# A change to a kernel

A Trainium2 kernel in raw Bass. Each change is traced through the code before it is run; then its result is given, and at the end why.

## The inputs

The reference program's inputs, by name, type and shape:

~~~text
L0_attn_a_hidden_states: float32 [4, 256, 512]
L0_attn_a_w_attn: float32 [512, 1536]
L0_attn_a_b_attn: float32 [1536]
L0_attn_a_w_proj: float32 [512, 512]
L0_attn_a_b_proj: float32 [512]
L0_attn_b_w_gate: float32 [1376, 512]
L0_attn_b_w_up: float32 [1376, 512]
L0_attn_b_w_down: float32 [512, 1376]
L0_ffn_gate_w: float32 [513, 3]
L0_ffn_gate_b: float32 [3]
L0_ffn_w1: float32 [3, 512, 512]
L0_ffn_b1: float32 [3, 512]
L0_ffn_w2: float32 [3, 512, 512]
L0_ffn_b2: float32 [3, 512]
~~~

## The kernel

This version passes the check below. Parts that the changes do not touch are left out, as marked.

~~~python
from contextlib import ExitStack
import numpy as np
import concourse.bass as bass
from concourse import mybir
F32 = mybir.dt.float32
BF16 = mybir.dt.bfloat16
U16 = mybir.dt.uint16
I32 = mybir.dt.int32
ALU = mybir.AluOpType
ACT = mybir.ActivationFunctionType
AX = mybir.AxisListType
P = 128
NEG = -1.0e30
EPS = 1e-5
TERMS = [(0, 0), (0, 1), (1, 0), (1, 1), (0, 2), (2, 0)]
BIAS_PARTS = 4
MAX_PARTS = 3
class Step:
    def __init__(self, var, mul, add):
        self.var, self.mul, self.add = var, mul, add
    def index(self):
        return self.var * self.mul + self.add
class Signal:
    def __init__(self, sem, per, credit=0):
        self.sem, self.per, self.credit = sem, per, credit
        self.waited = Signal.waits
    def count(self, step, k):
        if isinstance(step, Step):
            return step.var * (step.mul * self.per) + (step.add * self.per + k + self.credit)
        return step * self.per + (k + self.credit)
def need(eng, signal, step, k):
    if isinstance(step, int) and signal.count(step, k) <= 0:
        return
    eng.wait_ge(signal.sem, signal.count(step, k))
def need_apart(eng, signal, step, k):
    need(eng, signal, step, k)
    if not isinstance(step, int):
        eng.sem_inc(signal.waited, 1)
def shift(step, n):
    return Step(step.var, step.mul, step.add + n) if isinstance(step, Step) else step + n
class NormSignals:
    def __init__(self, sig, name):
        self.stat = sig(name + "_stat", 2)
        self.rstd = sig(name + "_rstd", 2)
        self.rows = sig(name + "_rows", 1)
class RouteSignals:
    def __init__(self, sig, name, E):
        self.logit = sig(name + "_logit", E, credit=1)
        self.mag = sig(name + "_mag", 1, credit=1)
        self.sums = sig(name + "_sums", 1)
        self.shifted = sig(name + "_shifted", 1)
        self.exp = sig(name + "_exp", 1)
        self.rank = sig(name + "_rank", 1)
        self.spread = sig(name + "_spread", 1)
        self.chain = sig(name + "_chain", 0)
        self.coef = sig(name + "_coef", 1)
class FFNSignals:
    def __init__(self, sig, name, E):
        self.row = sig(name + "_row", 1)
        self.hT_ps = sig(name + "_hT_ps", 1)
        self.hT = sig(name + "_hT", 1)
        self.pre = sig(name + "_pre", 2)
        self.fun = sig(name + "_fun", 6)
        self.mix = sig(name + "_mix", 8)
        self.aT_ps = sig(name + "_aT_ps", 2)
        self.aT = sig(name + "_aT", 2)
        self.y_ps = sig(name + "_y_ps", 1)
        self.y_add = sig(name + "_y_add", 1, credit=1)
        self.b2_add = sig(name + "_b2_add", E)
class MLPSignals:
    def __init__(self, sig, picks, slow):
# ... lines 72 to 80 left out
        self.pick = sig("mlp_pick", picks)
# ... lines 82 to 87 left out
        self.y_add = sig("mlp_y_add", 1, credit=1)
def index(step):
    return step.index() if isinstance(step, Step) else step
def tile_step(b, j, tiles):
    return b * tiles + j if isinstance(b, int) else Step(b, tiles, j)
def alibi_slopes(n):
    base = 2 ** (-2 ** (-(np.log2(n) - 3)))
    return (base ** np.arange(1, n + 1, dtype=np.float32)).astype(np.float32)
def bf16_parts(a, n):
    out = []
    for _ in range(n):
        top = (a.astype(np.float32).view(np.uint32) & 0xFFFF0000).view(np.float32)
        out.append((top.view(np.uint32) >> 16).astype(np.uint16))
        a = a - top.astype(np.float64)
    return out
def alibi_rows(H, S):
    ramp = alibi_slopes(H).astype(np.float64)[:, None] * np.arange(S, dtype=np.float64)[None, :]
    one = np.full((H, S), 0x3F80, np.uint16)
    k_rows, q_rows = [], []
    for kp, qp in zip(bf16_parts(ramp, BIAS_PARTS), bf16_parts(-ramp, BIAS_PARTS)):
        k_rows += [kp, one]
        q_rows += [one, qp]
    k_rows += [one] * MAX_PARTS
    return np.stack(k_rows), np.stack(q_rows)
def build(nc, x_in, w_attn, b_attn, w_proj, b_proj, w_gate, w_up, w_down,
          gate_w, gate_b, w1_in, b1_in, w2_in, b2_in, k_alibi, q_alibi, out, stop=None):
    B, S, D = x_in.shape
    H = k_alibi.shape[1]
    HD = D // H
    KC = D // P
    T = B * S // P
    TB = S // P
    E = w1_in.shape[0]
    I = w_gate.shape[0]
    IC = (I + P - 1) // P
    G = 4
    NG = H // G
    HT = D // P
    H8 = P // HD
    TROWS = len(TERMS) * HD
    SROWS = TROWS + 2 * BIAS_PARTS
    MROWS = SROWS + MAX_PARTS
    SCALE = 1.0 / HD
    KEEP = I - I // 2
    BITS = 31
    PROBES, FIRST_GUESS, STEP, AIM = 4, 0.78, 0.0011, KEEP - 8
    VISION = int(S * 0.3)
    assert TB == 2 and D == 512
    with ExitStack() as ctx:
        def sem(name):
            return ctx.enter_context(nc.semaphore(name))
        def sig(name, per, credit=0):
            return Signal(sem(name), per, credit)
        at = [32 * ((nc.sbuf_base + 31) // 32)]
        def sb(name, shape, dt, offset=None):
            size = {F32: 4, I32: 4, BF16: 2, U16: 2}[dt]
            n = size
            for s in shape[1:]:
                n *= s
            if offset is None:
                offset = at[0]
                at[0] += 32 * ((n + 31) // 32)
                assert at[0] <= nc.sbuf_usable_end, (name, at[0])
            return nc.alloc_sbuf_tensor_at(name, shape, dt, offset=offset)
# ... lines 152 to 162 left out
        NBIAS = 3 * D + D + E * D
# ... lines 164 to 258 left out
        ps = ctx.enter_context(nc.psum_tensor("ps", [P, 8, 512], F32))
# ... lines 260 to 271 left out
        k_out = sig("k_out", TB)
        tr_ps = sig("tr_ps", 4)
        part1 = sig("part1", 4)
        res1 = sig("res1", 4)
# ... lines 276 to 279 left out
        GHALF = NG // 2
# ... lines 281 to 285 left out
        nmT_ok = sig("nmT_ok", 1)
# ... lines 287 to 297 left out
        x_add = sig("x_add", TB, credit=TB)
        norm2, norm3, norm4 = NormSignals(sig, "norm2"), NormSignals(sig, "norm3"), NormSignals(sig, "norm4")
        route1, route2 = RouteSignals(sig, "route1", E), RouteSignals(sig, "route2", E)
        ffn1, ffn2 = FFNSignals(sig, "ffn1", E), FFNSignals(sig, "ffn2", E)
        SLOW = 1 + 4 * BITS + 8
        PICKS = 1 + 3 * (PROBES - 1) + 10
        mlp = MLPSignals(sig, PICKS, SLOW)
# ... lines 305 to 307 left out
        cuts = nc.dram_tensor("cuts", (2, 3, D, S), BF16, kind="Internal").ap()
# ... lines 309 to 317 left out
        ROW_BANK, CHECK_BANK, PROD_BANK, Y_BANK = 6, 7, (6, 7, 6), 7
        block = ctx.enter_context(nc.Block())
        @block.sync
        def _(sp):
# ... lines 322 to 332 left out
            sp.dma_start(wproj[:, :, :], w_proj.rearrange("(c p) n -> p c n", p=P)).then_inc(wproj_in, 16)
            def gather(b, before):
                for side in range(2):
                    need(sp, part3, b, 2 * side + 2)
# ... lines 337 to 339 left out
                for half in range(2):
                    need(sp, sT_ps, before, (half + 1) * GHALF)
                    hs = slice(half * H // 2, (half + 1) * H // 2)
                    for side, stack in enumerate((qst, kst)):
                        for t, term in enumerate(TERMS):
# ... lines 345 to 347 left out
                            ).then_inc(scat[half].sem, 16)
            def maxima(b):
                need(sp, nmT_ok, b, 1)
                for m in range(MAX_PARTS):
                    sp.dma_start(qst[SROWS + m:SROWS + m + 1, :, :],
                                 nmaxT[m * H:(m + 1) * H, :]).then_inc(nm_in.sem, 16)
# ... lines 354 to 400 left out
        def _(pool):
            nc.gpsimd.memset(ident[:, :], 0.0).then_inc(ident_ok, 1)
            nc.gpsimd.memset(neg_half[:, :], -0.5).then_inc(ident_ok, 1)
            pool.wait_ge(ident_ok, 2)
            nc.gpsimd.affine_select(out=ident[:, :], in_=ident[:, :], compare_op=ALU.not_equal, fill=1.0,
                                    base=0, pattern=[[-1, P]], channel_multiplier=1).then_inc(ident_ok, 1)
            nc.gpsimd.memset(ones16[:, :], 1.0).then_inc(ident_ok, 1)
            def constants():
                nc.gpsimd.memset(maskS[:, :], 0.0).then_inc(consts, 1)
                nc.gpsimd.memset(maskT[:, :], 0.0).then_inc(consts, 1)
                nc.gpsimd.memset(vision[:, :], 1.0).then_inc(consts, 1)
                nc.gpsimd.memset(ones32[:, :], 1.0).then_inc(consts, 1)
                nc.gpsimd.memset(first_row[:, :], 1.0).then_inc(consts, 1)
                nc.gpsimd.memset(v_ones[:, :, :, HD:2 * HD], 1.0).then_inc(consts, 1)
                pool.wait_ge(ident_ok, 3)
                nc.gpsimd.tensor_copy(ident16[:, :], ident[:, :]).then_inc(consts, 1)
                pool.wait_ge(consts, 5)
                nc.gpsimd.affine_select(out=maskS[:, :], in_=maskS[:, :], compare_op=ALU.is_ge, fill=NEG,
                                        base=0, pattern=[[-1, P]], channel_multiplier=1).then_inc(consts, 1)
                nc.gpsimd.affine_select(out=maskT[:, :], in_=maskT[:, :], compare_op=ALU.is_ge, fill=NEG,
                                        base=0, pattern=[[1, P]], channel_multiplier=-1).then_inc(consts, 1)
                nc.gpsimd.affine_select(out=vision[:, :], in_=vision[:, :], compare_op=ALU.is_ge, fill=0.0,
                                        base=VISION - 1, pattern=[[0, P]], channel_multiplier=-1).then_inc(consts, 1)
                nc.gpsimd.affine_select(out=first_row[:, :], in_=first_row[:, :], compare_op=ALU.is_ge, fill=0.0,
                                        base=0, pattern=[[0, P]], channel_multiplier=-1).then_inc(consts, 1)
                pool.wait_ge(consts, 10)
                nc.gpsimd.tensor_tensor(text[:, :], ones32[:, :], vision[:, :], ALU.subtract).then_inc(consts, 1)
                for i in range(1 + 2 * 8):
                    nc.gpsimd.memset(numbers[:, i:i + 1], float(i)).then_inc(bits_set, 1)
                for i in range(BITS):
                    nc.gpsimd.memset(bits[:, i:i + 1], 1 << (BITS - 1 - i)).then_inc(bits_set, 1)
            def ln(b):
                need_apart(pool, stat, b, 2 * TB)
                nc.gpsimd.tensor_scalar(spread[:, :], moments[:, :, 1], EPS, None, ALU.add).then_inc(rstd_ok.sem, 1)
                need(pool, rstd_ok, b, 1)
                nc.gpsimd.tensor_tensor(rstd[:, :], spread[:, :], neg_half[:, :], ALU.pow).then_inc(rstd_ok.sem, 1)
            def cut(b):
                for f in range(4):
                    side, pair = f // 2, f % 2
                    need(pool, part2, b, f + 1)
                    r = resid[:, f % 2, :].rearrange("p (h t) -> p h t", h=2)
                    nc.gpsimd.tensor_tensor(parts[:, side, 2, 2 * pair:2 * pair + 2, :], r,
                                            parts[:, side, 1, 2 * pair:2 * pair + 2, :], ALU.subtract
                                            ).then_inc(part3.sem, 1)
            def values(b):
                need(pool, qv_out, b, 2 * TB)
                need_apart(pool, pv_ps, b - 1, NG)
                nc.gpsimd.tensor_copy(v_ones[:, :, :, 0:HD],
                                      v_stage[:, :, :].rearrange("p j (h d) -> p j h d", d=HD)).then_inc(v_copy.sem, 1)
            def norm(signals, step):
                need_apart(pool, signals.stat, step, 2)
                nc.gpsimd.tensor_scalar(ln_spread[:, :], ln_moments[:, 1:2], EPS, None,
                                        ALU.add).then_inc(signals.rstd.sem, 1)
                need(pool, signals.rstd, step, 1)
                nc.gpsimd.tensor_tensor(ln_rstd[:, :], ln_spread[:, :], neg_half[:, 0:1],
                                        ALU.pow).then_inc(signals.rstd.sem, 1)
            ln(0)
            constants()
            cut(0)
            values(0)
            with pool.Fori(0, B - 1) as b:
                ln(b + 1)
                cut(b + 1)
                values(b + 1)
                for j in range(TB):
                    norm(norm2, tile_step(b, j, TB))
            for j in range(TB):
                norm(norm2, tile_step(B - 1, j, TB))
            if stop == 0:
                return
            def take_row(ffn, n, i, before):
                need(pool, before.rows, n, 1)
                need_apart(pool, ffn.hT_ps, shift(n, -2), 1)
                nc.gpsimd.tensor_copy(h_cur[:, i, :], h_all[:, index(n), :]).then_inc(ffn.row.sem, 1)
            def ffn_pool(ffn, before, after):
                for n in range(2):
                    take_row(ffn, n, n, before)
                with pool.Fori(0, T // 2 - 1) as b:
                    for i in range(2):
                        take_row(ffn, Step(b, 2, 2 + i), i, before)
                        if after is not None:
                            norm(after, Step(b, 2, i))
                if after is not None:
                    for n in range(T - 2, T):
                        norm(after, n)
            ffn_pool(ffn1, norm2, norm3)
            if stop == 1:
# ... lines 488 to 500 left out
        def _(act):
# ... lines 502 to 511 left out
            def project(b):
                for j in range(TB):
                    need(act, hT_ps, b, j + 1)
                    nc.scalar.copy(actT[:, :, j * P:(j + 1) * P],
                                   work[j].rearrange("p (c t) -> p c t", c=KC)).then_inc(hT_ok.sem, 1)
                for j in range(TB):
                    need(act, qkv_ps, b, 3 * j + 1)
                    nc.scalar.mul(qk_tok[:, j, 0:D], work[j % 2], SCALE).then_inc(qv_out.sem, 1)
                    need(act, qkv_ps, b, 3 * j + 3)
                    nc.scalar.copy(v_stage[:, j, :], work[j % 2]).then_inc(qv_out.sem, 1)
            def maxima(b):
                need(act, nmT_ps, b, 1)
                nc.scalar.copy(nmaxT[0:MAX_PARTS * H, :],
                               work[0].bitcast(BF16)[0:MAX_PARTS * H, 0:S]).then_inc(nmT_ok.sem, 1)
            def cut(b):
                for f in range(4):
                    side, pair = f // 2, f % 2
                    need(act, tr_ps, b, f + 1)
                    nc.scalar.copy(parts[:, side, 0, 2 * pair:2 * pair + 2, :],
                                   work[f % 2].rearrange("p (h t) -> p h t", h=2)).then_inc(part1.sem, 1)
                    if f >= 1:
                        second_part(b, f - 1)
                second_part(b, 3)
            def second_part(b, f):
                side, pair = f // 2, f % 2
                need(act, res1, b, f + 1)
                nc.scalar.copy(parts[:, side, 1, 2 * pair:2 * pair + 2, :],
                               resid[:, f % 2, :].rearrange("p (h t) -> p h t", h=2)).then_inc(part2.sem, 1)
            def attend(b):
                for g in range(NG):
                    need(act, sT_ps, b, g + 1)
                    if g >= 2:
                        need(act, pv_ps, b, g - 1)
                    nc.scalar.activation(probsT[:, g % 2, :].rearrange("p (k n) -> p k n", k=3), slot[g % 2],
                                         ACT.Exp).then_inc(exp_ok.sem, 1)
                for j in range(TB):
                    need(act, oT_ps, b, j + 1)
                    nc.scalar.copy(actT[:, :, j * P:(j + 1) * P],
                                   work[j].rearrange("p (c t) -> p c t", c=KC)).then_inc(oT_ok.sem, 1)
                for j in range(TB):
                    magnitudes(norm2, route1, tile_step(b, j, TB))
            def magnitudes(norm, route, step):
                need(act, norm.rows, step, 1)
                t = index(step)
                need(act, route.mag, shift(step, -1), 1)
                nc.scalar.activation(abs_junk[:, :], h_all[:, t, :], ACT.Abs,
                                     accum_out=abs_sum[:, bass.ds(t, 1)]).then_inc(route.mag.sem, 1)
            project(0)
            cut(0)
            with act.Fori(0, B - 1) as b:
                project(b + 1)
                maxima(b)
                cut(b + 1)
                attend(b)
            maxima(B - 1)
            attend(B - 1)
            if stop == 0:
                return
            def route_act(route):
                need(act, route.shifted, 0, 1)
                nc.scalar.activation(tiny[:, 10, :], tiny[:, 0, :], ACT.Exp).then_inc(route.exp.sem, 1)
            def functions(ffn, n, i, s):
                need(act, ffn.pre, n, s + 1)
                need(act, ffn.mix, shift(n, -1), 4 * (s + 1))
                x = ps[:, 2 * i + s, :]
                nc.scalar.activation(funs[:, s, 0, :], x, ACT.Tanh).then_inc(ffn.fun.sem, 1)
                nc.scalar.activation(funs[:, s, 1, :], x, ACT.Gelu).then_inc(ffn.fun.sem, 1)
                nc.scalar.activation(funs[:, s, 2, :], x, ACT.Tanh, scale=0.5).then_inc(ffn.fun.sem, 1)
# ... lines 580 to 593 left out
            def ffn_act(ffn):
                ffn_act_step(ffn, 0, 0, False, True, False)
                ffn_act_step(ffn, 1, 1, False, True, True)
                with act.Fori(0, T // 2 - 1) as b:
                    for i in range(2):
                        ffn_act_step(ffn, Step(b, 2, 2 + i), i, True, True, True)
                ffn_act_step(ffn, T, 0, True, False, True)
                ffn_act_step(ffn, T + 1, 1, True, False, False)
# ... lines 602 to 605 left out
            def rows_of(u):
                return min(P, I - u % IC * P)
# ... lines 608 to 616 left out
            def gate_act(n, i):
                need(act, mlp.hT_ps, n, 1)
                nc.scalar.copy(hT[:, i, :, :], ps[:, ROW_BANK, :].rearrange("p (c t) -> p c t", c=KC)
                               ).then_inc(mlp.hT.sem, 1)
            def sizes(n):
                need(act, mlp.gate, n, 1)
                need(act, mlp.prod, shift(n, -1), 3)
                need(act, mlp.slow, shift(n, -1), SLOW)
                nc.scalar.activation(mlp_s[:, :], gate_ps, ACT.Silu).then_inc(mlp.silu.sem, 1)
                need(act, mlp.silu, n, 1)
                nc.scalar.activation(mlp_size[:, :], mlp_s[:, :], ACT.Abs,
                                     accum_out=size_sum[:, :]).then_inc(mlp.size.sem, 1)
# ... lines 629 to 660 left out
        def _(dve):
            def ln(b, first):
                for j in range(TB):
                    x = x_sb[:, b * TB + j, :]
                    nc.vector.bn_stats(stats[:, j, :], x).then_inc(stat.sem, 1)
                need_apart(dve, stat, b, TB)
                for j in range(TB):
                    nc.vector.bn_aggr(moments[:, j, :], stats[:, j, :]).then_inc(stat.sem, 1)
                need(dve, rstd_ok, b, 2)
                for j in range(TB):
                    nc.vector.tensor_scalar(h_sb[:, j, :], x_sb[:, b * TB + j, :], moments[:, j, 0:1],
                                            rstd[:, j:j + 1], ALU.subtract, ALU.mult).then_inc(h_ok.sem, 1)
            def keys(b, j):
                need(dve, qkv_ps, b, 3 * j + 2)
                nc.vector.tensor_copy(qk_tok[:, j, D:2 * D], work[1 - j % 2]).then_inc(k_out.sem, 1)
            def residues(b):
                for f in range(4):
                    side, pair = f // 2, f % 2
                    need(dve, part1, b, f + 1)
                    if f >= 2:
                        need(dve, part3, b, f - 1)
                    r = resid[:, f % 2, :].rearrange("p (h t) -> p h t", h=2)
                    nc.vector.tensor_tensor(r, work[f % 2].rearrange("p (h t) -> p h t", h=2),
                                            parts[:, side, 0, 2 * pair:2 * pair + 2, :],
                                            ALU.subtract).then_inc(res1.sem, 1)
            def maxima(b, between):
                for g in range(NG):
                    need(dve, s_ps, b, g + 1)
                    sl = slot[g % 2]
                    nc.vector.tensor_reduce(nmax[:, 0, g * G:(g + 1) * G],
                                            sl[:, 0, :].rearrange("p (h k) -> p h k", h=G),
                                            AX.X, ALU.max, negate=True).then_inc(max_ok.sem, 1)
                    nc.vector.tensor_reduce(nmax[:, 1, g * G:(g + 1) * G],
                                            sl[:, 1:3, :].rearrange("p s (h k) -> p (s h) k", h=2),
                                            AX.X, ALU.max, negate=True).then_inc(max_ok.sem, 1)
                    between(g)
                need(dve, max_ok, b, 2 * NG)
                nc.vector.tensor_copy(nmax_p[:, :, 0, :], nmax[:, :, :]).then_inc(nm_cut.sem, 1)
                need(dve, nm_cut, b, 1)
                nc.vector.tensor_tensor(nmax_r[:, :, :], nmax[:, :, :], nmax_p[:, :, 0, :],
                                        ALU.subtract).then_inc(nm_cut.sem, 1)
                need(dve, nm_cut, b, 2)
                nc.vector.tensor_copy(nmax_p[:, :, 1, :], nmax_r[:, :, :]).then_inc(nm_cut.sem, 1)
                need(dve, nm_cut, b, 3)
                nc.vector.tensor_tensor(nmax_p[:, :, 2, :], nmax_r[:, :, :], nmax_p[:, :, 1, :],
                                        ALU.subtract).then_inc(nm_cut.sem, 1)
            def attend(b):
                def normalise(g):
                    need(dve, oTr_ps, b, g + 1)
                    o = work[g % 2][:, S:2 * S].rearrange("p (j h e) -> p j h e", j=TB, h=G)
                    nc.vector.reciprocal(rden[:, g % 2, :].rearrange("p (j h) -> p j h", j=TB),
                                         o[:, :, :, HD]).then_inc(rden_ok.sem, 1)
                    need(dve, rden_ok, b, g + 1)
                    r = rden[:, g % 2, :].rearrange("p (j h) -> p j h", j=TB).unsqueeze(3)
                    nc.vector.tensor_tensor(
                        o_tok[:, :, g * G * HD:(g + 1) * G * HD].rearrange("p j (h d) -> p j h d", h=G),
                        o[:, :, :, 0:HD], r.broadcast_to([P, TB, G, HD]), ALU.mult).then_inc(norm_ok.sem, 1)
                for g in range(NG):
                    need(dve, pv_ps, b, g + 1)
                    nc.vector.tensor_copy(outT[:, g % 2, :], work[g % 2][:, 0:S]).then_inc(outT_ok.sem, 1)
                    if g >= 1:
                        normalise(g - 1)
                normalise(NG - 1)
                for j in range(TB):
                    need(dve, y_ps, b, j + 1)
                    x = x_sb[:, b * TB + j, :]
                    nc.vector.tensor_tensor(x, work[j], x, ALU.add).then_inc(x_add.sem, 1)
                for j in range(TB):
                    t = tile_step(b, j, TB)
                    need_apart(dve, x_add, b, j + 1)
                    norm(norm2, t)
                    logit_rows(norm2, route1, t)
            def norm(signals, step):
                x = x_sb[:, index(step), :]
                nc.vector.bn_stats(ln_stats[:, :], x).then_inc(signals.stat.sem, 1)
                need_apart(dve, signals.stat, step, 1)
                nc.vector.bn_aggr(ln_moments[:, :], ln_stats[:, :]).then_inc(signals.stat.sem, 1)
                need(dve, signals.rstd, step, 2)
                nc.vector.tensor_scalar(h_all[:, index(step), :], x, ln_moments[:, 0:1], ln_rstd[:, :],
                                        ALU.subtract, ALU.mult).then_inc(signals.rows.sem, 1)
            def logit_rows(norm, route, step):
                need(dve, norm.rows, step, 1)
                t = index(step)
                for e in range(E):
                    need(dve, route.logit, step, e)
                    nc.vector.scalar_tensor_tensor(out=junk[:, :], in0=h_all[:, t, :], scalar=1.0,
                                                   in1=gate_v[:, 0:D, e], op0=ALU.mult, op1=ALU.mult,
                                                   accum_out=logits[:, t, e:e + 1]).then_inc(route.logit.sem, 1)
            def cut_bias(lo, hi, n):
                r = t = b_raw[0:65, lo:hi]
                nc.vector.tensor_copy(b_p1[0:65, lo:hi], r).then_inc(bias_cut, 1)
                dve.wait_ge(bias_cut, n + 1)
                nc.vector.tensor_tensor(t, r, b_p1[0:65, lo:hi], ALU.subtract).then_inc(bias_cut, 1)
                dve.wait_ge(bias_cut, n + 2)
                nc.vector.tensor_copy(b_p2[0:65, lo:hi], t).then_inc(bias_cut, 1)
                nc.vector.tensor_copy(bias3[0:1, lo:hi], b_p1[0:1, lo:hi]).then_inc(bias_cut, 1)
                dve.wait_ge(bias_cut, n + 3)
                nc.vector.tensor_copy(bias3[32:33, lo:hi], b_p2[32:33, lo:hi]).then_inc(bias_cut, 1)
                nc.vector.tensor_tensor(bias3[64:65, lo:hi], t[64:65], b_p2[64:65, lo:hi],
                                        ALU.subtract).then_inc(bias_cut, 1)
            nc.vector.memset(b_raw[0:65, :], 0.0).then_inc(bias_zero, 1)
            nc.vector.memset(bias3[0:65, :], 0.0).then_inc(bias_zero, 1)
            dve.sem_inc(x_add.sem, TB)
            dve.sem_inc(route1.logit.sem, 1)
            dve.sem_inc(route2.logit.sem, 1)
            dve.wait_ge(x_first, 16)
            ln(0, True)
            dve.wait_ge(bias_in, 48)
            dve.wait_ge(bias_zero, 2)
            cut_bias(B_ATTN, B_ATTN + 3 * D, 0)
            for j in range(TB):
                keys(0, j)
            residues(0)
            dve.wait_ge(bias_in2, 96)
            cut_bias(B_PROJ, NBIAS, 6)
            dve.wait_ge(x_rest, 16)
            dve.wait_ge(gate_in, 48)
            with dve.Fori(0, B - 1) as b:
                ln(b + 1, True)
                maxima(b, lambda g: keys(b + 1, (g - 2) // 3) if g in (2, 5) else None)
                residues(b + 1)
                attend(b)
            maxima(B - 1, lambda g: None)
            attend(B - 1)
            if stop == 0:
                return
            def route_dve(route):
                done = [0]
                def link(ins):
                    done[0] += 1
                    ins.then_inc(route.chain.sem, 1)
                    dve.wait_ge(route.chain.sem, done[0])
                def row(i, n):
                    return tiny[:, i, 0:n]
# ... lines 795 to 873 left out
            def finish(ffn, n, after, route):
                need(dve, ffn.y_ps, n, 1)
                t = index(n)
                x = x_sb[:, t, :]
                nc.vector.tensor_tensor(x, ps[:, 6, :], x, ALU.add).then_inc(ffn.y_add.sem, 1)
                need(dve, ffn.y_add, n, 1)
                for e in range(E):
                    nc.vector.scalar_tensor_tensor(out=x, in0=b2_row[:, e, :], scalar=coef_b2[:, t, e:e + 1], in1=x,
                                                   op0=ALU.mult, op1=ALU.add).then_inc(ffn.b2_add.sem, 1)
                    need_apart(dve, ffn.b2_add, n, e + 1)
                if after is not None:
                    norm(after, n)
            def ffn_dve_step(ffn, n, i, after, back, front, mid):
                if mid:
                    mix(ffn, shift(n, -1), 1 - i, 1)
                if back:
                    finish(ffn, shift(n, -2), after, None)
                if front:
                    mix(ffn, n, i, 0)
            def ffn_dve(ffn, after):
                dve.sem_inc(ffn.y_add.sem, 1)
                ffn_dve_step(ffn, 0, 0, after, False, True, False)
                ffn_dve_step(ffn, 1, 1, after, False, True, True)
                with dve.Fori(0, T // 2 - 1) as b:
                    for i in range(2):
                        ffn_dve_step(ffn, Step(b, 2, 2 + i), i, after, True, True, True)
                ffn_dve_step(ffn, T, 0, after, True, False, True)
                ffn_dve_step(ffn, T + 1, 1, after, True, False, False)
            route_dve(route1)
            ffn_dve(ffn1, norm3)
            if stop == 1:
                return
            def search(n):
                k = [0]
                def link(ins):
                    ins.then_inc(mlp.pick.sem, 1)
                    k[0] += 1
                    need_apart(dve, mlp.pick, n, k[0])
                need_apart(dve, mlp.size, n, 1)
                link(nc.vector.tensor_scalar(guess[:, :], size_sum[:, :], FIRST_GUESS / I, None, ALU.mult))
                for probe in range(PROBES - 1):
                    link(nc.vector.tensor_scalar(mlp_flag[:, :], mlp_size[:, :], guess[:, :], None, ALU.is_ge, ALU.add,
                                                 accum_out=cut_count[:, :]))
                    link(nc.vector.tensor_scalar(guess_step[:, :], cut_count[:, :], STEP, 1.0 - STEP * AIM,
                                                 ALU.mult, ALU.add))
                    link(nc.vector.tensor_tensor(guess[:, :], guess[:, :], guess_step[:, :], ALU.mult))
                link(nc.vector.tensor_scalar(mlp_flag[:, :], mlp_size[:, :], guess[:, :], None, ALU.is_ge, ALU.add,
                                             accum_out=cut_count[:, :]))
                link(nc.vector.tensor_scalar(short[:, :], cut_count[:, :], -1.0, float(KEEP), ALU.mult, ALU.add))
                link(nc.vector.tensor_copy(ladder[:, 0:1], guess[:, :]))
                need_apart(dve, mlp.prodT_ps, shift(n, -1), 3)
                link(nc.vector.scalar_tensor_tensor(out=mlp_prod[:, :], in0=mlp_size[:, :], scalar=guess[:, :],
                                                    in1=mlp_size[:, :], op0=ALU.is_lt, op1=ALU.mult))
                link(nc.vector.max(ladder[:, 1:9], mlp_prod[:, :]))
                link(nc.vector.scalar_tensor_tensor(out=mlp_prod[:, :], in0=mlp_prod[:, :], scalar=ladder[:, 8:9],
                                                    in1=mlp_prod[:, :], op0=ALU.is_lt, op1=ALU.mult))
                link(nc.vector.max(ladder[:, 9:17], mlp_prod[:, :]))
                link(nc.vector.scalar_tensor_tensor(out=pickout[:, :], in0=numbers[:, :], scalar=short[:, :],
                                                    in1=ladder[:, :], op0=ALU.is_equal, op1=ALU.mult,
                                                    accum_out=threshold[:, :]))
                link(nc.vector.tensor_scalar(mlp_flag[:, :], mlp_size[:, :], threshold[:, :], None, ALU.is_ge, ALU.add,
                                             accum_out=cut_count[:, :]))
                link(nc.vector.tensor_scalar(failed[:, :], cut_count[:, :], float(KEEP), None, ALU.not_equal))
                assert k[0] == PICKS, (k[0], PICKS)
            def product(n):
                need(dve, mlp.up, n, 1)
                nc.vector.tensor_tensor(mlp_prod[:, :], mlp_s[:, :], up_ps, ALU.mult).then_inc(mlp.prod.sem, 1)
                need(dve, mlp.prod, n, 1)
                nc.vector.tensor_tensor(mlp_prod[:, :], mlp_prod[:, :], mlp_flag[:, :], ALU.mult
                                        ).then_inc(mlp.prod.sem, 1)
                need_apart(dve, mlp.check, n, 1)
                nc.vector.tensor_copy(failures[0:1, :], check_ps).then_inc(mlp.prod.sem, 1)
                need_apart(dve, mlp.prod, n, 3)
                some = dve.value_load(failures[0:1, 0:1], min_val=0, max_val=P)
                with dve.If(some > 0):
# ... lines 949 to 951 left out
            def search_bits(n):
                nc.vector.memset(cut_at[:, :], 0).then_inc(mlp.slow.sem, 1)
                with dve.Fori(0, BITS) as bit:
                    def after(k):
                        dve.wait_ge(mlp.slow.sem, mlp.slow.count(n, 1) + (bit * 4 + k))
                    after(0)
                    nc.vector.tensor_tensor(cut_try[:, :], cut_at[:, :], bits[:, bass.ds(bit, 1)],
# ... lines 959 to 970 left out
                def link(ins):
                    ins.then_inc(mlp.slow.sem, 1)
                    k[0] += 1
                    if k[0] < SLOW:
                        need(dve, mlp.slow, n, k[0])
# ... lines 976 to 990 left out
            def mlp_finish(n, i):
                need(dve, mlp.y_ps, n, 1)
                x = x_sb[:, index(n), :]
                nc.vector.tensor_tensor(x, ps[:, Y_BANK, :], x, ALU.add).then_inc(mlp.y_add.sem, 1)
                need_apart(dve, mlp.y_add, n, 1)
                norm(norm4, n)
                logit_rows(norm4, route2, n)
            dve.sem_inc(mlp.y_add.sem, 1)
            dve.wait_ge(bits_set, BITS + 17)
            def mlp_dve_step(n, i, back):
                search(n)
                if back:
                    mlp_finish(shift(n, -1), 1 - i)
                product(n)
# ... lines 1005 to 1015 left out
        def _(pe):
            def biased(out_ap, at_col, first):
                return nc.tensor.matmul(out_ap, ones16[0:65, :], bias3[0:65, at_col:at_col + D], start=first, stop=False)
            def turn_rows(b):
                need(pe, h_ok, b, TB)
                for j in range(TB):
                    need(pe, x_add, b - 2, j + 1)
                    for c in range(KC):
                        m = nc.tensor.transpose(work[j][:, c * P:(c + 1) * P],
                                                h_sb[:, j, c * P:(c + 1) * P], ident[:, :])
                    m.then_inc(hT_ps.sem, 1)
            def project_part(b, j, n, wait_bias=None):
                w = work[(3 * j + n) % 2]
                if j == 0 and n == 0:
                    need(pe, hT_ok, b, 1)
                elif j == 0 and n == 1:
                    need(pe, hT_ok, b, 2)
                elif (j, n) in ((0, 2), (1, 1), (1, 2)):
                    need(pe, qv_out, b, {(0, 2): 1, (1, 1): 2, (1, 2): 3}[(j, n)])
                else:
                    need(pe, k_out, b, 1)
                for c in range(KC):
                    nc.tensor.matmul(w, actT[:, c, j * P:(j + 1) * P], wqkv[:, c, n * D:(n + 1) * D],
                                     start=(c == 0), stop=False)
                if wait_bias:
                    wait_bias()
                nc.tensor.matmul(w, ones16[0:65, :], bias3[0:65, B_ATTN + n * D:B_ATTN + (n + 1) * D],
                                 start=False, stop=True).then_inc(qkv_ps.sem, 1)
            def project(b, wait_bias):
                for j in range(TB):
                    for n in range(3):
                        project_part(b, j, n, wait_bias if (j, n) == (0, 0) else None)
            def turn(b, before):
                for f in range(4):
                    side, pair = f // 2, f % 2
                    if f == 0:
                        need(pe, qv_out, b, 3)
                        need(pe, k_out, b, 2)
                        need(pe, nmT_ok, before, 1)
                    elif f == 1:
                        need(pe, qv_out, b, 4)
                    else:
                        need(pe, res1, b, f - 1)
                    for i in range(2):
                        for j in range(TB):
                            m = nc.tensor.transpose(
                                work[f % 2][:, i * S + j * P:i * S + (j + 1) * P],
                                qk_tok[:, j, side * D + (2 * pair + i) * P:side * D + (2 * pair + i + 1) * P],
                                ident[:, :])
                    m.then_inc(tr_ps.sem, 1)
            def masked(bank, mask, cols):
                return nc.tensor.matmul(cols, ident16[:, :], mask, start=True, stop=False, skip_group_check=True)
            def diagonal(mask, n):
                return mask[:, :].unsqueeze(1).broadcast_to([P, n, P])
            def scores(b, between):
                for g in range(NG):
                    if g % GHALF == 0:
                        need(pe, scat[g // GHALF], b, scat[g // GHALF].per)
                    sl = slot[g % 2]
                    if g >= 2:
                        need(pe, max_ok, b, 2 * (g - 1))
                    nc.tensor.matmul(sl[:, 0, :].rearrange("p (h k) -> p h k", h=G), ident16[:, :], diagonal(maskS, G),
                                     start=True, stop=False, skip_group_check=True)
                    for s in range(2):
                        nc.tensor.matmul(sl[:, 1 + s, :].rearrange("p (h k) -> p h k", h=2)[:, :, P:S], ident16[:, :],
                                         diagonal(maskS, 2), start=True, stop=False, skip_group_check=True)
                    for i in range(G):
                        h = g * G + i
                        nc.tensor.matmul(sl[:, 0, i * P:(i + 1) * P], qst[0:SROWS, h, 0:P],
                                         kst[0:SROWS, h, 0:P], start=False, stop=True, skip_group_check=True)
                        m = nc.tensor.matmul(sl[:, 1 + i // 2, (i % 2) * S:(i % 2 + 1) * S],
                                             qst[0:SROWS, h, P:S], kst[0:SROWS, h, :],
                                             start=False, stop=True, skip_group_check=True)
                    m.then_inc(s_ps.sem, 1)
                    between(g)
            def maxima(b, wait_bank):
                need(pe, nm_cut, b, 4)
                wait_bank()
                for j in range(TB):
                    m = nc.tensor.transpose(work[0].bitcast(BF16)[0:MAX_PARTS * H, j * P:(j + 1) * P],
                                            nmax_p[:, j, :, :].rearrange("p m h -> p (m h)"), ident16[:, :])
                m.then_inc(nmT_ps.sem, 1)
# ... lines 1098 to 1128 left out
            def back(b, g):
                need(pe, outT_ok, b, g + 1)
                for j in range(TB):
                    m = nc.tensor.transpose(work[g % 2][:, S + j * P:S + (j + 1) * P],
                                            outT[:, g % 2, j * P:(j + 1) * P], ident[:, :])
                m.then_inc(oTr_ps.sem, 1)
            def attend(b, last):
                need(pe, nm_in, b, nm_in.per)
                need(pe, v_copy, b, 1)
                for g in range(NG + 2):
                    if g < NG:
                        scores_t(b, g)
                    if 1 <= g <= NG:
                        n = g - 1
                        if n >= 2:
                            need(pe, norm_ok, b, n - 1)
                        elif last:
                            need(pe, x_add, b - 1, TB)
                        else:
                            need(pe, res1, b + 1, 4)
                        weigh(b, n)
                    if g >= 2:
                        back(b, g - 2)
                need(pe, norm_ok, b, NG)
                for j in range(TB):
                    for c in range(KC):
                        m = nc.tensor.transpose(work[j][:, c * P:(c + 1) * P], o_tok[:, j, c * P:(c + 1) * P],
                                                ident[:, :])
                    m.then_inc(oT_ps.sem, 1)
                for j in range(TB):
                    need(pe, oT_ok, b, j + 1)
                    for c in range(KC):
                        nc.tensor.matmul(work[j], actT[:, c, j * P:(j + 1) * P], wproj[:, c, :],
                                         start=(c == 0), stop=False)
                    nc.tensor.matmul(work[j], ones16[0:65, :], bias3[0:65, B_PROJ:B_PROJ + D],
                                     start=False, stop=True).then_inc(y_ps.sem, 1)
            pe.wait_ge(ident_ok, 4)
            turn_rows(0)
            pe.wait_ge(wqkv_in, 16 * KC)
            project(0, lambda: pe.wait_ge(bias_cut, 6))
            pe.wait_ge(consts, 11)
            turn(0, -1)
            pe.wait_ge(alibi_in, 32)
            pe.wait_ge(wproj_in, 16)
            pe.wait_ge(bias_cut, 12)
            with pe.Fori(0, B - 1) as b:
                def between(g):
                    if g == 0:
                        turn_rows(b + 1)
                    elif g <= 3 * TB:
                        project_part(b + 1, (g - 1) // 3, (g - 1) % 3)
                scores(b, between)
                maxima(b, lambda: need(pe, k_out, b + 1, 2))
                turn(b + 1, b)
                attend(b, False)
            scores(B - 1, lambda g: None)
            maxima(B - 1, lambda: need(pe, x_add, B - 2, 1))
            attend(B - 1, True)
            if stop == 0:
                return
            def route_pe(route):
                need(pe, route.mag, T - 1, 1)
                first, second = abs_sum[:, 0:T:2], abs_sum[:, 1:T:2]
                nc.tensor.matmul(ps[:, 7, 0:B], vision[:, :], first, start=True, stop=True, skip_group_check=True)
                nc.tensor.matmul(ps[:, 7, B:2 * B], text[:, :], first, start=True, stop=False, skip_group_check=True)
                nc.tensor.matmul(ps[:, 7, B:2 * B], ones32[:, :], second, start=False, stop=True,
                                 skip_group_check=True).then_inc(route.sums.sem, 1)
                need(pe, route.rank, 0, 1)
                nc.tensor.matmul(ps[:, 7, 0:2 * E * B], first_row[:, :], tiny[:, 20, :].bitcast(BF16)[:, 0:2 * E * B],
                                 start=True, stop=True).then_inc(route.spread.sem, 1)
# ... lines 1199 to 1233 left out
            def expert_of(n):
                if isinstance(n, Step):
                    b = n.var + n.add // 2
                    return bass.ds(b, 1)
                return slice(n // 2, n // 2 + 1)
            def ffn_pe(ffn, route):
                need(pe, route.coef, 0, 1)
                ffn_pe_step(ffn, 0, 0, False, True)
                ffn_pe_step(ffn, 1, 1, False, True)
                with pe.Fori(0, T // 2 - 1) as b:
                    for i in range(2):
                        ffn_pe_step(ffn, Step(b, 2, 2 + i), i, True, True)
                ffn_pe_step(ffn, T, 0, True, False)
                ffn_pe_step(ffn, T + 1, 1, True, False)
# ... lines 1248 to 1269 left out
            def wide(first_bank, n_hT, w, signal):
                for q in range(0, I, D):
                    m = min(D, I - q)
                    for c in range(KC):
                        last = nc.tensor.matmul(ps[:, first_bank + q // D, 0:m], hT[:, n_hT, c, :], w[:, c, q:q + m],
                                                start=(c == 0), stop=(c == KC - 1))
                last.then_inc(signal.sem, 1)
            def mlp_turn_row(n, i):
                need(pe, mlp.row, n, 1)
                for c in range(KC):
                    last = nc.tensor.transpose(ps[:, ROW_BANK, c * P:(c + 1) * P],
                                               h_cur[:, i, c * P:(c + 1) * P], ident[:, :])
                last.then_inc(mlp.hT_ps.sem, 1)
            def mlp_gate(n, i):
                need(pe, mlp.hT, n, 1)
                need(pe, mlp.silu, shift(n, -1), 1)
                wide(0, i, wgT, mlp.gate)
# ... lines 1287 to 1339 left out
_INS = ["L0_attn_a_hidden_states", "L0_attn_a_w_attn", "L0_attn_a_b_attn", "L0_attn_a_w_proj", "L0_attn_a_b_proj",
        "L0_attn_b_w_gate", "L0_attn_b_w_up", "L0_attn_b_w_down", "L0_ffn_gate_w", "L0_ffn_gate_b",
        "L0_ffn_w1", "L0_ffn_b1", "L0_ffn_w2", "L0_ffn_b2"]
def kernel(**inputs):
# ... lines 1344 to 1347 left out
    B, S, D = arrays["in_" + _INS[0]].shape
    arrays["k_alibi"], arrays["q_alibi"] = alibi_rows(32, S)
    args = [nc.dram_tensor(n, a.shape, mybir.dt.from_np(a.dtype), kind="ExternalInput").ap()
            for n, a in arrays.items()]
    out = nc.dram_tensor("out", (B, S, D), F32, kind="ExternalOutput").ap()
# ... lines 1353 to 1356 left out
~~~

## The check

Each version is built for the chip and then run in the instruction-level simulator with its race detector on. The run must end, and the outputs must be finite and agree with the reference within bounds. A version can fail by a data race, a semaphore race, a deadlock, NaN or inf, wrong values, a read of memory that it has not written, or a refusal by the build. The simulator fills memory that was never written with NaN and refuses most reads of bytes that still belong to an earlier tile.

## Change 1, to the kernel above

~~~diff
--- before.py
+++ after.py
@@ -458,14 +458,18 @@
             constants()
             cut(0)
             values(0)
-            with pool.Fori(0, B - 1) as b:
-                ln(b + 1)
-                cut(b + 1)
-                values(b + 1)
+            ln(1)
+            cut(1)
+            values(1)
+            with pool.Fori(0, B - 2) as b:
+                ln(b + 2)
+                cut(b + 2)
+                values(b + 2)
                 for j in range(TB):
                     norm(norm2, tile_step(b, j, TB))
-            for j in range(TB):
-                norm(norm2, tile_step(B - 1, j, TB))
+            for b in (B - 2, B - 1):
+                for j in range(TB):
+                    norm(norm2, tile_step(b, j, TB))
             if stop == 0:
                 return
             def take_row(ffn, n, i, before):
@@ -523,15 +527,16 @@
                 need(act, nmT_ps, b, 1)
                 nc.scalar.copy(nmaxT[0:MAX_PARTS * H, :],
                                work[0].bitcast(BF16)[0:MAX_PARTS * H, 0:S]).then_inc(nmT_ok.sem, 1)
-            def cut(b):
-                for f in range(4):
+            def cut(b, fs):
+                for f in fs:
                     side, pair = f // 2, f % 2
                     need(act, tr_ps, b, f + 1)
                     nc.scalar.copy(parts[:, side, 0, 2 * pair:2 * pair + 2, :],
                                    work[f % 2].rearrange("p (h t) -> p h t", h=2)).then_inc(part1.sem, 1)
                     if f >= 1:
                         second_part(b, f - 1)
-                second_part(b, 3)
+                if 3 in fs:
+                    second_part(b, 3)
             def second_part(b, f):
                 side, pair = f // 2, f % 2
                 need(act, res1, b, f + 1)
@@ -548,8 +553,6 @@
                     need(act, oT_ps, b, j + 1)
                     nc.scalar.copy(actT[:, :, j * P:(j + 1) * P],
                                    work[j].rearrange("p (c t) -> p c t", c=KC)).then_inc(oT_ok.sem, 1)
-                for j in range(TB):
-                    magnitudes(norm2, route1, tile_step(b, j, TB))
             def magnitudes(norm, route, step):
                 need(act, norm.rows, step, 1)
                 t = index(step)
@@ -557,14 +560,17 @@
                 nc.scalar.activation(abs_junk[:, :], h_all[:, t, :], ACT.Abs,
                                      accum_out=abs_sum[:, bass.ds(t, 1)]).then_inc(route.mag.sem, 1)
             project(0)
-            cut(0)
+            cut(0, range(4))
             with act.Fori(0, B - 1) as b:
                 project(b + 1)
+                cut(b + 1, (0, 1))
                 maxima(b)
-                cut(b + 1)
+                cut(b + 1, (2, 3))
                 attend(b)
             maxima(B - 1)
             attend(B - 1)
+            for t in range(T):
+                magnitudes(norm2, route1, t)
             if stop == 0:
                 return
             def route_act(route):
@@ -704,7 +710,11 @@
                 need(dve, nm_cut, b, 3)
                 nc.vector.tensor_tensor(nmax_p[:, :, 2, :], nmax_r[:, :, :], nmax_p[:, :, 1, :],
                                         ALU.subtract).then_inc(nm_cut.sem, 1)
-            def attend(b):
+            def second_norm(b, j):
+                t = tile_step(b, j, TB)
+                norm(norm2, t)
+                logit_rows(norm2, route1, t)
+            def attend(b, tail):
                 def normalise(g):
                     need(dve, oTr_ps, b, g + 1)
                     o = work[g % 2][:, S:2 * S].rearrange("p (j h e) -> p j h e", j=TB, h=G)
@@ -720,16 +730,13 @@
                     nc.vector.tensor_copy(outT[:, g % 2, :], work[g % 2][:, 0:S]).then_inc(outT_ok.sem, 1)
                     if g >= 1:
                         normalise(g - 1)
+                    if tail and g in (2, 5):
+                        second_norm(b - 1, g // 3)
                 normalise(NG - 1)
                 for j in range(TB):
                     need(dve, y_ps, b, j + 1)
                     x = x_sb[:, b * TB + j, :]
                     nc.vector.tensor_tensor(x, work[j], x, ALU.add).then_inc(x_add.sem, 1)
-                for j in range(TB):
-                    t = tile_step(b, j, TB)
-                    need_apart(dve, x_add, b, j + 1)
-                    norm(norm2, t)
-                    logit_rows(norm2, route1, t)
             def norm(signals, step):
                 x = x_sb[:, index(step), :]
                 nc.vector.bn_stats(ln_stats[:, :], x).then_inc(signals.stat.sem, 1)
@@ -775,13 +782,19 @@
             cut_bias(B_PROJ, NBIAS, 6)
             dve.wait_ge(x_rest, 16)
             dve.wait_ge(gate_in, 48)
-            with dve.Fori(0, B - 1) as b:
+            def step(b, tail):
                 ln(b + 1, True)
                 maxima(b, lambda g: keys(b + 1, (g - 2) // 3) if g in (2, 5) else None)
                 residues(b + 1)
-                attend(b)
+                attend(b, tail)
+            step(0, False)
+            with dve.Fori(0, B - 2) as b:
+                step(b + 1, True)
             maxima(B - 1, lambda g: None)
-            attend(B - 1)
+            attend(B - 1, True)
+            for j in range(TB):
+                dve.wait_ge(x_add.sem, x_add.count(B - 1, TB))
+                second_norm(B - 1, j)
             if stop == 0:
                 return
             def route_dve(route):
@@ -908,7 +921,7 @@
                 def link(ins):
                     ins.then_inc(mlp.pick.sem, 1)
                     k[0] += 1
-                    need_apart(dve, mlp.pick, n, k[0])
+                    need(dve, mlp.pick, n, k[0])
                 need_apart(dve, mlp.size, n, 1)
                 link(nc.vector.tensor_scalar(guess[:, :], size_sum[:, :], FIRST_GUESS / I, None, ALU.mult))
                 for probe in range(PROBES - 1):
@@ -924,9 +937,11 @@
                 need_apart(dve, mlp.prodT_ps, shift(n, -1), 3)
                 link(nc.vector.scalar_tensor_tensor(out=mlp_prod[:, :], in0=mlp_size[:, :], scalar=guess[:, :],
                                                     in1=mlp_size[:, :], op0=ALU.is_lt, op1=ALU.mult))
+                need_apart(dve, mlp.pick, n, k[0])
                 link(nc.vector.max(ladder[:, 1:9], mlp_prod[:, :]))
                 link(nc.vector.scalar_tensor_tensor(out=mlp_prod[:, :], in0=mlp_prod[:, :], scalar=ladder[:, 8:9],
                                                     in1=mlp_prod[:, :], op0=ALU.is_lt, op1=ALU.mult))
+                need_apart(dve, mlp.pick, n, k[0])
                 link(nc.vector.max(ladder[:, 9:17], mlp_prod[:, :]))
                 link(nc.vector.scalar_tensor_tensor(out=pickout[:, :], in0=numbers[:, :], scalar=short[:, :],
                                                     in1=ladder[:, :], op0=ALU.is_equal, op1=ALU.mult,
@@ -1045,15 +1060,17 @@
                 for j in range(TB):
                     for n in range(3):
                         project_part(b, j, n, wait_bias if (j, n) == (0, 0) else None)
-            def turn(b, before):
-                for f in range(4):
+            def turn(b, before, fs):
+                for f in fs:
                     side, pair = f // 2, f % 2
                     if f == 0:
                         need(pe, qv_out, b, 3)
                         need(pe, k_out, b, 2)
-                        need(pe, nmT_ok, before, 1)
                     elif f == 1:
                         need(pe, qv_out, b, 4)
+                    elif f == 2:
+                        need(pe, res1, b, 1)
+                        need(pe, nmT_ok, before, 1)
                     else:
                         need(pe, res1, b, f - 1)
                     for i in range(2):
@@ -1167,7 +1184,7 @@
             pe.wait_ge(wqkv_in, 16 * KC)
             project(0, lambda: pe.wait_ge(bias_cut, 6))
             pe.wait_ge(consts, 11)
-            turn(0, -1)
+            turn(0, -1, range(4))
             pe.wait_ge(alibi_in, 32)
             pe.wait_ge(wproj_in, 16)
             pe.wait_ge(bias_cut, 12)
@@ -1178,8 +1195,9 @@
                     elif g <= 3 * TB:
                         project_part(b + 1, (g - 1) // 3, (g - 1) % 3)
                 scores(b, between)
-                maxima(b, lambda: need(pe, k_out, b + 1, 2))
-                turn(b + 1, b)
+                turn(b + 1, b, (0, 1))
+                maxima(b, lambda: need(pe, res1, b + 1, 1))
+                turn(b + 1, b, (2, 3))
                 attend(b, False)
             scores(B - 1, lambda g: None)
             maxima(B - 1, lambda: need(pe, x_add, B - 2, 1))
~~~

### Trace

1. Hunks in order.
   - Pool: `ln/cut/values(1)` are peeled. The loop runs `Fori(0, B - 2)` with `ln/cut/values(b + 2)` and then `norm(norm2, ...b...)`. The norms of batches B-2 and B-1 come after it. Semaphores: stat, part2/3, qv_out, pv_ps, norm2.
   - ACT `cut(b, fs)`: split into f=0,1 and f=2,3 around `maxima(b)`. Touches `parts`, `work[0/1]`, `nmaxT`.
   - ACT `magnitudes`: moved out of `attend` to a static loop over T at the end.
   - DVE `attend(b, tail)`: `second_norm(b - 1, g // 3)` is put at g=2 and g=5. The trailing norm with its `need_apart(dve, x_add, b, j + 1)` is removed.
   - DVE main: `step(0, False)`, a loop of `step(b + 1, True)`, then `attend(B - 1, True)` and the two last norms behind a wait on x_add.
   - DVE `search`: `need` in `link`, with `need_apart` before the two `max` instructions.
   - PE `turn(b, before, fs)`: f=0,1 before `maxima(b)`, f=2,3 after it. The waits on nmT_ok and res1 move.

2. The `parts` and `work` split. Could the early f=0 transpose overwrite `work[0]` while it is still read? It waits `need(pe, qv_out, b, 3)` and `need(pe, k_out, b, 2)`, which cover the q, v and k reads of `work[0]`. Then f=1 waits for qv_out 4, which covers `work[1]`.
   PE `maxima(b)` now writes `work[0]` behind `need(pe, res1, b + 1, 1)`. The first residue waited for `part1` 1, so both the ACT read and the DVE read of `work[0]` are over. Transpose f=2 waits `need(pe, nmT_ok, before, 1)`, so the ACT copy of the maxima is over; f=3 waits for res1 2. For `turn(0, -1, range(4))` the nmT_ok count is -1+1=0 and is skipped. The PSUM order holds.

3. Does the split create a cycle? DVE finishes `maxima(b)` (nm_cut 4) before `residues(b + 1)`. Residue 0 needs part1 1, from ACT f=0, from tr_ps 1, which PE issues before its own `maxima`. ACT `second_part(b + 1, 0)` needs res1 1, which is available. ACT `maxima(b)` needs nmT_ps, which PE gives after res1 1. Then f=2, `second_part(1)`, f=3, `second_part(2)`, `second_part(3)` keep the old order of part1 and part2. No cycle here.

4. Could ACT overwrite `parts` for b+1 while the gather DMAs of batch b still read it? ACT f=0 follows tr_ps of b+1, which PE issues after `scores(b)`. Those waited `need(pe, scat[g // GHALF], b, scat[g // GHALF].per)` at g=0 and g=4, the full counts of both halves of the gather. The inner DMA lines of `gather` are partly left out, but the scat transfers shown are its last stage. The waits shown hold.

5. `second_norm(b - 1, j)` reads `x_sb` rows that DVE wrote at the end of `attend(b - 1)`, and the explicit x_add wait is gone. The Trainium skill states, on the Vector engine's page, that the drain between two Vector instructions does not make a same-engine read-after-write safe, so some wait must cover it.
   In a middle trip PE runs `turn_rows(b + 1)` inside `scores(b)` and waits `need(pe, x_add, b - 2, j + 1)` evaluated at b+1, that is x_add of batch b-1 for both j. That precedes every weigh of batch b, and DVE waits for pv_ps of batch b up to 3 before g=2 ends. For the last batch `elif last: need(pe, x_add, b - 1, TB)` does it. The read is ordered through PE.

6. Who answers the norm inside `attend`? DVE `norm` issues `bn_stats` and `bn_aggr`, then stops at `need(dve, signals.rstd, step, 2)`. Only Pool's `norm(norm2, ...)` increments norm2.rstd. With H=32 (`alibi_rows(32, S)`) and G=4, NG=8.
   Take the first loop trip, b=0. DVE runs `step(1, True)`, so `attend(1, True)`, and at g=2 runs `second_norm(0, 0)`, waiting for norm2.rstd >= 2.
   Pool, trip b=0, runs in order `ln(2)`, `cut(2)`, `values(2)`, and only then `norm(norm2, tile 0)`.

7. What does `values(2)` wait for? `need_apart(pool, pv_ps, b - 1, NG)` becomes pv_ps of batch 1, count 8: all eight weighs of batch 1. It stands between Pool and the norm in Pool's own stream, so the norm cannot be passed over it.
   Can PE finish the eight weighs while DVE stands at g=2? PE's `attend` has `if n >= 2: need(pe, norm_ok, b, n - 1)`. Weigh 7 needs norm_ok 6, that is `normalise(5)`. DVE has reached only `normalise(1)`, since `second_norm` at g=2 follows `normalise(g - 1)`. So norm_ok of batch 1 stands at 2. Weigh 3 (needs 2) can go; weigh 4 (needs 3) cannot. The body of `weigh` is left out, but the printed `norm_ok` wait precedes its call, and DVE's `need(dve, pv_ps, b, g + 1)` fixes one pv_ps count per group.

8. The cycle closes: DVE waits for Pool's rstd of tile 0. Pool waits in `values(2)` for pv_ps of batch 1 to be complete. PE waits at weigh 4 for norm_ok 3, which is `normalise(2)`, behind the DVE wait. Could the credits break it? NormSignals.rstd has no credit in `sig(name + "_rstd", 2)`, and no other engine shown increments it. The passing form avoided this because DVE's norm came after its whole `attend(b)`, when pv_ps of b was complete.

9. Does it depend on B? The loop runs for B >= 3. At the last batch there is no `values(B)`, so that `second_norm` would be answered. B is 4 by the input list: `L0_attn_a_hidden_states` is [4, 256, 512].

10. Remaining places. The static `magnitudes` wait on rows t+1 and their own chain with credit 1, as with static steps before; nothing in the attention phase printed here waits for mag. The closing `dve.wait_ge(x_add.sem, x_add.count(B - 1, TB))` is 2(B-1)+2+2 = 2B+2, exactly the TB credit plus 2B increments. In `search` every link still waits for its own count before the next instruction, and the two `max` keep a separate wait besides.

11. Weighing: PSUM order, `parts` reuse and the `x_sb` read are all covered. The Pool order of `values(b + 2)` before `norm(norm2, b)` against the DVE norm at g=2 forms a three-engine cycle on the first loop trip, on every schedule. The forecast is a deadlock.

Verdict before the run: it deadlocks (chance of passing: 4 in 100).

### Result

The version deadlocked.

~~~text
DeadlockException: Deadlock detected!
simulate(): machine quiescent with 5 timeline(s) still parked — deadlock:
  Core 0: DVE waits for PL, PL waits for PE, PE waits for DVE.
  The program has branches, so an instruction said to be still to come may never run.
  Core 0: DVE is stuck at I-1577 (RegisterAlu, just before kernel.py:746): norm2_rstd (Sem148) is 0 and must be >= 2. PL I-437 (TensorScalarPtr, kernel.py:452) would add 1, but comes 4 instructions after I-429, where PL is stuck; 11 more instructions would add to it.
  Core 0: PL is stuck at I-429 (EventSemaphore, just before kernel.py:448): pv_ps (Sem138) is 12 and must be >= 16. PE I-3729 (Matmult, kernel.py:1142) adds 1 on each pass of its loop, and PE is stuck in that loop at I-3825; 15 more instructions would add to it.
  Core 0: PE is stuck at I-3825 (RegisterAlu, just before kernel.py:1137): norm_ok (Sem142) is 10 and must be >= 11. DVE I-1550 (TensorTensor, kernel.py:725) adds 1 on each pass of its loop, and DVE is stuck in that loop at I-1577; 15 more instructions would add to it.
  Core 0: ACT is stuck at I-786 (EventSemaphore, just before kernel.py:550): sT_ps (Sem136) is 14 and must be >= 15. PE I-3704 (Matmult, kernel.py:1128) adds 1 on each pass of its loop, and PE is stuck in that loop at I-3825; 15 more instructions would add to it.
  Core 0: SP is stuck at I-227 (DMACopy, kernel.py:345): sT_ps (Sem136) is 14 and must be >= 16. PE I-3704 (Matmult, kernel.py:1128) adds 1 on each pass of its loop, and PE is stuck in that loop at I-3825; 15 more instructions would add to it.
~~~

## Trying a fix

Step 8 found this cycle: DVE wants norm2_rstd 2 and has 0, Pool wants pv_ps 16 and has 12, PE wants norm_ok 11 and has 10. Pool must answer both `norm2` rows of batch b before `values(b + 2)`, after `cut(b + 2)`, matching DVE's order.

~~~diff
--- before.py
+++ after.py
@@ -465,7 +465,7 @@
                 ln(b + 2)
                 cut(b + 2)
+                for j in range(TB):
+                    norm(norm2, tile_step(b, j, TB))
                 values(b + 2)
-                for j in range(TB):
-                    norm(norm2, tile_step(b, j, TB))
             for b in (B - 2, B - 1):
                 for j in range(TB):
~~~

DVE asks for `ln(b + 2)`, the residues of b+2, then the two norms during `attend(b + 1, True)`; Pool now follows that order. PE needs `v_copy` of b+2 only in the next attend, and `values(b + 2)` still precedes `ln(b + 3)`, which guards `v_stage`. Counts and space stay unchanged. The remaining risk is a race hidden behind the deadlock, in the moved norms or the reduced `need_apart` calls of `search`. Chance of passing: 82 in 100.

The patched version passed the check.

The run confirms that the new Pool order ends the deadlock and that the check finds no race behind it; the patched version was not run on a chip. The patch cures the cycle and keeps the whole change. The new order closes no other cycle through the weighs: `values(b + 2)` waits for weigh 7, and weigh 7 already waited for `normalise(5)`, which DVE issues after the norm at g = 5. No other printed place needs mending.

## Why change 1 failed

The rule comes from the code: a wait in an engine's stream holds every later instruction of that stream. Before the change, DVE's norm was the last part of `attend(b)`, after every `normalise`, so Pool's wait in `values` could always be met.

A chip would hang too (not run): the waits are unsatisfiable by the code, and the Trainium skill's page on debugging hangs lists unsatisfiable semaphore waits as a cause.

The trace in hindsight. The forecast of the trace was right, and by the true cause. Steps 6 to 8 decided it, and they hold.

Step 8 is loose in one wording: the old norm was the last part of `attend(b)`, not after it; its conclusion stands.

Step 9 is borne out: the loop body was reached, so B is at least 3. Step 4 leans partly on the left-out inner lines of `gather`, and step 7 on the unseen `weigh`, whose count of one per group the pv_ps value bears out. The patched version keeps the arrangements of steps 2 to 5, so the check raised nothing against them; that settles nothing for the chip.

To carry over. When a change moves work on one engine into the middle of a loop whose partner engine answers it, check every wait that precedes the answer in the partner's stream, and whether it needs something the first engine does only after the moved work.
